# A change to a kernel

A Trainium2 kernel in raw Bass. Each change is traced through the code before it is run; then its result is given, and at the end why.

## The inputs

From the reference program:

~~~python
kernel_name = 'mk_gps_d1_gnn_r8_9b73bc'
~~~

The reference program's inputs, by name, type and shape:

~~~text
x: float32 [1250, 512]
src: int32 [21250]
dst: int32 [21250]
L0_gnn_gate_W: float32 [512, 4]
L0_gnn_gate_b: float32 [4]
L0_gnn_Wl: float32 [4, 2, 512, 512]
L0_gnn_bl: float32 [4, 2, 512]
L0_gnn_Wr: float32 [4, 2, 512, 512]
L0_mix_w_qkv: float32 [512, 1536]
L0_mix_w_out: float32 [512, 512]
L0_mix_b_out: float32 [512]
L0_ffn_gate_w: float32 [16, 512]
L0_ffn_expert_bias: float32 [16]
L0_ffn_shared_gate_up: float32 [1024, 512]
L0_ffn_shared_down: float32 [512, 512]
L0_ffn_expert_gate_up: float32 [16, 1024, 512]
L0_ffn_expert_down: float32 [16, 512, 512]
~~~

## The kernel

This version passes the check below. Parts that the changes do not touch are left out, as marked.

~~~python
import math
from contextlib import ExitStack
import concourse.bass as bass
from concourse import mybir
from concourse.alu_op_type import AluOpType as ALU
F32, F32R, BF16 = mybir.dt.float32, mybir.dt.float32r, mybir.dt.bfloat16
I16, I32, U32 = mybir.dt.int16, mybir.dt.int32, mybir.dt.uint32
ACT = mybir.ActivationFunctionType
AX = mybir.AxisListType
P = 128
N, D, E = 1250, 512, 21250
NT = math.ceil(N / P)
NP = NT * P
LAST = N - (NT - 1) * P
KD = D // P
CHUNKS = [(0, 428), (428, 426), (854, 426)]
EPS = 1e-5
ET = math.ceil(E / P)
EFULL = E // P
ETAIL = E - EFULL * P
WIN = 32
NW = NP // WIN
VISITS = 6
LONG = 3 * NW
ETP = ET + VISITS
KEY = 1312
WC = NT * WIN
PAIR_AFTER_Q = {2 * p + 1: p for p in range(6)}
PAIR_AFTER_KV = {i: 6 + i for i in range(NT)}
PAIR_AFTER_O = {2 * q + 1: 16 + q for q in range(4)}
GE = 4
HP = 4
VW = 130
NE, TOPK, FF = 16, 3, 512
GU = 2 * FF
ROUTED = (TOPK * N + NE * P) // P
TILES = NT + ROUTED
ROW = 528
GCOL, SCOL, TCOL = D, D + 4, D + 8
WB = GU // P + D // P
RB = 4
PREP_BANKS = (4, 6, 7)
DUMP = N
def program(nc, x, src, dst, gate_w, gate_b, wl, bl, wr, w_qkv, w_out, b_out, ffn_gate, ffn_bias,
            sh_gu, sh_dn, ex_gu, ex_dn, out):
    ctx = ExitStack()
    base = (nc.sbuf_base + 63) // 64 * 64
    def at(name, shape, dtype, offset):
        return nc.alloc_sbuf_tensor_at(name, shape, dtype, offset=base + offset)
    size = {F32: 4, F32R: 4, BF16: 2, I16: 2, I32: 4, U32: 4}
    place = [0]
    def here(name, shape, dtype):
        n = size[dtype]
        for s in shape[1:]:
            n *= s
        t = at(name, shape, dtype, place[0])
        place[0] += (n + 31) // 32 * 32
        assert base + place[0] <= nc.sbuf_usable_end, (name, place[0])
        return t
    ident = here("ident", [P, P], F32)
    ones_row = here("ones_row", [1, P], F32)
# ... lines 62 to 67 left out
    b1 = here("b1", [P, GE * KD], F32)
    bounds_i = here("bounds_i", [1, 3 * NW + 1], I32)
    ones_r = here("ones_r", [P, 2], F32R)
    fill = here("fill", [P, ROW], F32)
    place[0] = X0 = (place[0] + 255) // 256 * 256
    X = here("X", [P, NT, D], F32)
    XN = here("XN", [P, NT, D], F32)
    XT = here("XT", [P, KD, NP], F32)
    AT = here("AT", [P, NT, NP], I16)
    R0 = place[0]
    XN_L = at("XN_L", [P, NT, D], F32R, X0 + NT * D * 4)
    K = here("K", [P, NT, D], F32)
    V = here("V", [P, NT, HP, VW], F32)
    QT = here("QT", [P, KD, NP], F32)
    W0 = place[0]
    WQKV = here("WQKV", [P, KD, 3 * D], F32)
    WO = at("WO", [P, KD, D], F32, W0)
    expo = [here(f"expo{i}", [P, 512], F32) for i in range(2)]
    KVB = here("KVB", [P, HP, P], F32)
    KSB = here("KSB", [P, HP, P], F32)
# ... lines 88 to 105 left out
    place[0] = R0
# ... lines 107 to 114 left out
    row_f = here("row_f", [1, 3 * NW], F32)
    row_d = here("row_d", [1, NW], F32)
    place[0] = R0
    GT = here("GT", [P, KD, NP], F32)
    XN_H = at("XN_H", [P, NT, D], F32R, place[0])
    HT = here("HT", [P, KD, NP], F32)
    place[0] += 512
    W4 = [here(f"W{n}", [P, KD, D], F32) for n in ("l1", "r1", "l2", "r2")]
    b2 = here("b2", [1, D], F32)
    t1 = [here(f"t1_{i}", [P, D], F32) for i in range(2)]
    GH = here("GH", [P, NT, D], F32R)
    GL = at("GL", [P, NT, D], F32R, X0 + NT * D * 4)
    conv = [here(f"conv{i}", [P, NT, P], F32R) for i in range(2)]
    conv_low = here("conv_low", [P, NT, P], F32R)
    place[0] = X0 + NT * D * 4
    GUW = [here(f"GUW{s}", [P, 2, KD, GU], F32R) for s in "HL"]
    DNW = [here(f"DNW{s}", [P, 2, KD, D], F32R) for s in "HL"]
    raw = here("raw", [P, WB, D], F32)
# ... lines 133 to 146 left out
    XR = here("XR", [P, NT, ROW], F32)
# ... lines 148 to 158 left out
    M = here("M", [P, NT + 1, NE], F32)
# ... lines 160 to 167 left out
    upper = here("upper", [P, P], F32)
    ones2 = here("ones2", [P, P], F32)
    B = [ctx.enter_context(nc.psum_tensor(f"B{i}", [P, 512], F32)) for i in range(8)]
    slots = nc.dram_tensor("slots", [(TILES + 1) * P, ROW], F32, kind="Internal").ap()
    def sem(name):
        return ctx.enter_context(nc.semaphore(name))
    ready = {n: sem(n) for n in (
# ... lines 175 to 178 left out
        "at_pe", "den_done", "at_done", "o_pe", "o_done", "mix_setup",
        "hot_ready", "lhot_ready", "long_pe", "long_done", "at_ready", "win_pe", "win_done",
        "xn_h", "xn_l", "conv_done", "conv_l", "ag_low_pe", "ag_pe", "ag_inv", "ag_scaled", "ag_tpe", "ag_done",
        "h_pe", "h_done", "g_pe", "g_h", "g_done", "e_pe", "e_scaled", "e_gated", "e_done", "e_chain",
        "f_var", "f_std", "f_xn", "f_tpe", "f_tdone", "f_lg", "f_aff", "f_sel", "f_rank", "f_slots",
        "fill_made", "f_consts", "f_filled", "f_small", "f_placed", "f_shared", "f_base", "fgt_pe", "fgt_done",
        "prep_pe", "prep_h", "prep_l", "xg_in", "xt_tpe", "xt_h", "xt_l", "gate_pe", "up_pe",
        "sig_done", "hid_done", "h_tpe", "ht_h", "ht_l", "dn_pe", "y_done", "y_added", "y_free", "meta_done",
        "t_chain", "xg_read", "f_nt", "waited",
    )}
    w_in = [sem(f"w_in{i}") for i in range(4)]
    raw_in = [sem(f"raw_in{i}") for i in range(WB // RB)]
    S = ready
    block = ctx.enter_context(nc.Block())
    def cols(n):
        return slice(n * P, (n + 1) * P)
    def wait_first(eng, name, value):
        eng.wait_ge(S[name], value)
        eng.sem_inc(S["waited"], 1)
    def bank4(b):
        return B[b][:, :].rearrange("p (k n) -> p k n", k=KD)
    def experts(eng, tile):
        eng.wait_ge(S["f_nt"], 1)
        with eng.Fori(0, NE) as e:
            n = eng.value_load(nt_i[0:1, bass.ds(e, 1)], min_val=1, max_val=NT)
            tile(e, True)
            with eng.If(n > 1):
                with eng.Fori(1, n):
                    tile(e, False)
        n = eng.value_load(nt_i[0:1, NE:NE + 1], min_val=1, max_val=NT)
        with eng.Fori(0, n):
            tile(None, False)
    @block.sync
    def _(sp):
# ... lines 213 to 225 left out
        per = 8
# ... lines 227 to 230 left out
        sp.wait_ge(S["k_pe"], NT)
        sp.wait_ge(S["v_pe"], NT)
        sp.dma_start(WO[:, :, :], w_out.rearrange("(k p) n -> p k n", p=P)).then_inc(S["wqkv_in"], 16)
        mats = [wl[:, 0], wr[:, 0], wl[:, 1], wr[:, 1]]
        sp.wait_ge(S["o_pe"], NT)
        with sp.Fori(0, GE) as e:
            for m, (freed, per) in enumerate((("h_pe", 12), ("h_pe", 12), ("g_pe", NT), ("e_pe", NT))):
                sp.wait_ge(S[freed], e * per + 1)
                sp.dma_start(W4[m][:, :, :], mats[m][bass.ds(e, 1)].rearrange("o (k p) n -> p (o k) n", p=P)).then_inc(w_in[m], 16)
            sp.dma_start(b2[:, :], bl[bass.ds(e, 1), 1, :]).then_inc(w_in[3], 16)
        sp.wait_ge(S["e_done"], GE * NT + 2)
        sp.wait_ge(S["conv_done"], (GE + 1) * NT + 2)
        for r in range(WB // RB):
            w = sh_gu[r * RB * P:(r + 1) * RB * P, :] if r < 2 else sh_dn
            sp.dma_start(raw[:, r * RB:(r + 1) * RB, :], w.rearrange("(q p) d -> p q d", p=P)).then_inc(raw_in[r], 16)
# ... lines 246 to 250 left out
        sp.wait_ge(S["f_consts"], 1)
        sp.dma_start(slots[0:NP, :].rearrange("(t p) c -> p t c", p=P), XR[:, :, :]).then_inc(S["f_shared"], 16)
        def raw_blocks(e, r):
            w = ex_gu[bass.ds(e, 1), r * RB * P:(r + 1) * RB * P, :] if r < 2 else ex_dn[bass.ds(e, 1)]
            sp.dma_start(raw[:, r * RB:(r + 1) * RB, :], w.rearrange("o (q p) d -> p (o q) d", p=P)).then_inc(raw_in[r], 16)
# ... lines 256 to 262 left out
        def next_rows():
            g = sp.snap(tile_no, min_val=0, max_val=TILES - 1)
            sp.wait_ge(S["xt_tpe"], g + 1)
            sp.wait_ge(S["xg_read"], g + 1)
            sp.dma_start(xg[:, :], slots[bass.ds(g * P + P, P), :]).then_inc(S["xg_in"], 16)
            sp.reg_add(tile_no, tile_no, 1)
        sp.wait_ge(S["f_nt"], 1)
# ... lines 270 to 291 left out
    def _(pool):
        done = [0]
        def link(ins):
            done[0] += 1
            ins.then_inc(S["pool_chain"], 1)
            pool.wait_ge(S["pool_chain"], done[0])
# ... lines 298 to 301 left out
        link(pool.memset(e_raw[:, :, 1, :], 8191))
        pool.sem_inc(S["edge_fill"], 1)
        link(pool.memset(ones_r[:, :].bitcast(F32), 1.0))
        link(pool.memset(ident[:, :], 0.0))
        link(pool.affine_select(out=ident[:, :], in_=ident[:, :], compare_op=ALU.not_equal, fill=1.0,
                                base=0, pattern=[[-1, P]], channel_multiplier=1))
        link(pool.memset(valid[:, :], 1.0))
        link(pool.affine_select(out=valid[:, :], in_=valid[:, :], compare_op=ALU.is_ge, fill=0.0,
                                base=N - 1, pattern=[[-P, NT]], channel_multiplier=-1))
# ... lines 311 to 323 left out
        for e in range(GE):
            pool.dma_start(b1_rows[e * KD:(e + 1) * KD, :],
                           bl[e, 0].rearrange("(k p) -> k p", p=P)).then_inc(S["small_in"], 16)
        pool.dma_start(gw[:, :, :], gate_w.rearrange("(k p) n -> p k n", p=P)).then_inc(S["small_in"], 16)
        pool.dma_start(gb[:, :], gate_b.partition_broadcast(P)).then_inc(S["small_in"], 16)
# ... lines 329 to 340 left out
        for i in range(NT):
            pool.wait_ge(S["xn_h"], i + 1)
            pool.tensor_tensor(XN_L[:, i, :], XN[:, i, :], XN_H[:, i, :].bitcast(F32), ALU.subtract).then_inc(S["xn_l"], 1)
        pool.sem_inc(S["e_done"], 2)
        with pool.Fori(0, GE) as e:
            for i in range(NT):
                pool.wait_ge(S["e_gated"], e * NT + i + 3)
                pool.tensor_tensor(X[:, i, :], X[:, i, :], t1[i % 2][:, :], ALU.add).then_inc(S["e_done"], 1)
        pool.wait_ge(S["e_done"], GE * NT + 2)
        pool.wait_ge(S["conv_done"], (GE + 1) * NT + 2)
        link(pool.memset(XR[:, :, D:ROW], 0.0))
        pool.memset(XR[:, :, GCOL + TOPK:GCOL + TOPK + 1], 1.0)
        pool.iota(XR[:, :, SCOL + TOPK], pattern=[[P, NT]], base=0, channel_multiplier=1, **imprecise)
# ... lines 354 to 359 left out
        link(pool.affine_select(out=upper[:, :], in_=upper[:, :], compare_op=ALU.is_gt, fill=0.0,
                                base=0, pattern=[[1, P]], channel_multiplier=-1))
# ... lines 362 to 371 left out
        pool.reg_mov(tile_no, 0)
        def tile(scatter=None):
            g = pool.snap(tile_no, min_val=0, max_val=TILES - 1)
            if scatter is not None:
                r = P if scatter < NT - 1 else LAST
                for k in range(TOPK):
                    pool.indirect_dma_start(
                        out=slots, out_offset=bass.IndirectOffsetOnAxis(ap=sl_u[0:r, k, scatter:scatter + 1], axis=0),
                        in_=XR[0:r, scatter, :], in_offset=None).then_inc(S["f_placed"], 16)
            add_rows(g)
            pool.reg_add(tile_no, tile_no, 1)
        def add_rows(g):
            wait_first(pool, "y_done", g + 2)
            pool.indirect_dma_start(
                out=out, out_offset=bass.IndirectOffsetOnAxis(ap=y_tok[:, 0:1], axis=0),
                in_=y[:, :], in_offset=None, compute_op=ALU.add).then_inc(S["y_added"], 16)
            pool.wait_ge(S["y_added"], g * 16 + 16)
            pool.sem_inc(S["y_free"], 1)
# ... lines 390 to 397 left out
        add_rows(pool.snap(tile_no, min_val=NT + NE, max_val=TILES))
    @block.scalar
    def _(act):
# ... lines 401 to 409 left out
        def window_pair(p):
            for w in (2 * p, 2 * p + 1):
                act.wait_ge(S["win_pe"], w + 1)
                act.activation(AT[:, :, w * WIN:(w + 1) * WIN],
                               B[6 + w % 2][:, 0:WC].rearrange("p (a w) -> p a w", a=NT), ACT.Copy).then_inc(S["win_done"], 1)
# ... lines 415 to 422 left out
        for i in range(NT):
# ... lines 424 to 430 left out
            act.activation(V[:, i, :, 0:P], B[4 + i % 2][:, :].rearrange("p (h m) -> p h m", h=HP),
                           ACT.Copy).then_inc(S["v_done"], 1)
            window_pair(PAIR_AFTER_KV[i])
        act.wait_ge(S["kv_pe"], HP)
        for n in range(12):
# ... lines 436 to 439 left out
            else:
                act.wait_ge(S["at_done"], n - 1)
            act.activation(expo[n % 2][:, 0:w], B[2 + n % 2][:, 0:w], ACT.Copy, bias=1e-6).then_inc(S["den_done"], 1)
            if n < NT:
                act.activation(XN_H[:, n, :], XN[:, n, :], ACT.Copy).then_inc(S["xn_h"], 1)
        for i in sorted(PAIR_AFTER_O):
            window_pair(PAIR_AFTER_O[i])
        act.wait_ge(S["at_ready"], 1)
        for i in range(2):
            act.activation(conv[i][:, :, :], AT[:, :, cols(i)], ACT.Copy).then_inc(S["conv_done"], 1)
        for i in range(NT):
            act.wait_ge(S["ag_inv"], i + 1)
            if i >= 2:
                act.wait_ge(S["ag_tpe"], i - 1)
            act.activation(t1[i % 2][:, :], B[4 + i % 2][:, :], ACT.Copy, scale=inv_nat[:, i:i + 1]).then_inc(S["ag_scaled"], 1)
            act.activation(conv[i % 2][:, :, :], AT[:, :, cols((i + 2) % NT)], ACT.Copy).then_inc(S["conv_done"], 1)
        act.wait_ge(S["ag_tpe"], NT)
        act.sem_inc(S["h_done"], 2)
        act.wait_ge(S["small_in"], 16 * (GE + 3))
        with act.Fori(0, GE) as e:
            for n in range(12):
                (c, w), j = CHUNKS[n // KD], n % KD
                wait_first(act, "h_pe", e * 12 + n + 2)
                act.activation(HT[:, j, c:c + w], B[n % 2][:, 0:w], ACT.Relu,
                               bias=b1[:, bass.ds(e * KD + j, 1)]).then_inc(S["h_done"], 1)
            for i in range(NT):
                act.wait_ge(S["g_pe"], e * NT + i + 2)
                act.activation(GH[:, i, :], B[2 + i % 2][:, :], ACT.Copy).then_inc(S["g_h"], 1)
            for i in range(NT):
                act.wait_ge(S["e_pe"], e * NT + i + 2)
                act.wait_ge(S["e_done"], e * NT + i + 1)
                act.activation(t1[i % 2][:, :], B[4 + i % 2][:, :], ACT.Copy,
                               scale=inv_nat[:, i:i + 1]).then_inc(S["e_scaled"], 1)
                act.activation(conv[i % 2][:, :, :], AT[:, :, cols((i + 2) % NT)], ACT.Copy).then_inc(S["conv_done"], 1)
        act.wait_ge(S["f_var"], 1)
        act.activation(rstd[:, 1, :], rstd[:, 0, :], ACT.Sqrt).then_inc(S["f_std"], 1)
        act.preload_act_table(ACT.Sigmoid)
        for q in range(WB):
            act.wait_ge(S["prep_pe"], q + 1)
            dest = GUW[0][:, 0, :, cols(q)] if q < GU // P else DNW[0][:, 0, :, cols(q - GU // P)]
            act.activation(dest, bank4(PREP_BANKS[q % 3]), ACT.Copy).then_inc(S["prep_h"], 1)
            if 1 <= q <= NT:
                act.wait_ge(S["f_tpe"], q)
                act.activation(xft[(q - 1) % 2][:, :, :], bank4((q - 1) % 2), ACT.Copy).then_inc(S["f_tdone"], 1)
        act.wait_ge(S["xt_tpe"], 1)
        act.activation(xt[0][:, :, :], bank4(2), ACT.Copy).then_inc(S["xt_h"], 1)
        act.wait_ge(S["f_lg"], NT)
        act.activation(aff[:, :, :], B[3][:, 0:NT * NE].rearrange("p (t e) -> p t e", e=NE),
                       ACT.Sigmoid).then_inc(S["f_aff"], 1)
        def xt_high(n):
            act.wait_ge(S["xt_tpe"], n)
            act.activation(xt[0][:, :, :], bank4(2), ACT.Copy).then_inc(S["xt_h"], 1)
        act.sem_inc(S["y_done"], 1)
        tile_no = act.alloc_register("act_tile")
        act.reg_mov(tile_no, 0)
        def rows(g):
            act.wait_ge(S["dn_pe"], g + 1)
            act.wait_ge(S["meta_done"], g + 2)
            act.wait_ge(S["y_free"], g + 1)
            act.activation(y[:, :], B[5][:, :], ACT.Copy, scale=y_gate[:, 0:1]).then_inc(S["y_done"], 1)
        def tile(e, first):
            g = act.snap(tile_no, min_val=0, max_val=TILES - 1)
            par = None if e is None else (e + 1) & 1
            def blocks(*qs):
                for q in qs if first else ():
                    wait_first(act, "prep_pe", e * WB + (WB + q + 1))
                    if q < GU // P:
                        dest = GUW[0][:, bass.ds(par, 1), :, cols(q)]
                    else:
                        dest = DNW[0][:, bass.ds(par, 1), :, cols(q - GU // P)]
                    act.activation(dest.rearrange("p o k n -> p (o k) n"), bank4(PREP_BANKS[q % 3]),
                                   ACT.Copy).then_inc(S["prep_h"], 1)
# ... lines 512 to 523 left out
        rows(act.snap(tile_no, min_val=NT + NE, max_val=TILES))
    @block.vector
    def _(dve):
        done = [0]
        def link(ins):
            done[0] += 1
            ins.then_inc(S["chain"], 1)
            dve.wait_ge(S["chain"], done[0])
# ... lines 532 to 564 left out
        T = B[2][:, :].rearrange("p (g k t) -> p g k t", g=2, k=2)
# ... lines 566 to 612 left out
        def feature(n, dest, e_tile, bank, exp_sem, done_sem):
            dve.wait_ge(S[exp_sem], n + 1)
            link(dve.tensor_scalar(e_tile, e_tile, 1.0, None, ALU.min))
            dve.scalar_tensor_tensor(dest, bank, 0.0, e_tile, op0=ALU.max, op1=ALU.add).then_inc(S[done_sem], 1)
        def one_hots(slot, v, tile_col, window):
            dve.tensor_scalar(low1[:, slot, v, :], iota_low[:, :], lowT[:, tile_col], None, ALU.is_equal)
            return dve.tensor_scalar(key1[:, slot, v, :], iota_key[:, :], keyT[:, tile_col],
                                     neg_win[:, window], ALU.subtract, ALU.is_equal)
        def hot_pair(p):
            for w in (2 * p, 2 * p + 1):
                lo = dve.value_load(bounds_i[0:1, w:w + 1], min_val=0, max_val=ET - 1)
                if w >= 2:
                    dve.wait_ge(S["win_pe"], w - 1)
                for v in range(VISITS):
                    one_hots(w % 2, v, bass.ds(lo + v, 1), slice(w, w + 1)).then_inc(S["hot_ready"], 1)
# ... lines 628 to 656 left out
        with dve.If(long > 0):
            more = dve.alloc_register("dve_more")
            dve.reg_mov(more, 1)
            with dve.Fori(0, NW) as w:
                at = dve.value_load(bounds_i[0:1, bass.ds(w + NW, 1)], min_val=VISITS, max_val=ETP - 1)
                end = dve.value_load(bounds_i[0:1, bass.ds(w + 2 * NW, 1)], min_val=VISITS, max_val=ETP - 1)
                with dve.If(end > at):
                    with dve.Fori(at, end) as t:
                        m = dve.snap(more, min_val=1, max_val=NW * ET)
                        one_hots(0, 0, bass.ds(t, 1), bass.ds(w, 1)).then_inc(S["lhot_ready"], 1)
                        dve.wait_ge(S["long_pe"], m)
                        part = AT[:, :, bass.ds(w * WIN, WIN)]
# ... lines 669 to 673 left out
        def low_counts(n, i):
            with dve.If(long > 0):
                dve.wait_ge(S["conv_done"], n + 1)
                dve.wait_ge(S["ag_low_pe"], n + 1)
                dve.tensor_tensor(conv_low[:, :, :], AT[:, :, cols(i)], conv[i % 2][:, :, :].bitcast(F32), ALU.subtract)\
                    .then_inc(S["conv_l"], 1)
        for i in range(NT):
            low_counts(i, i)
            dve.wait_ge(S["ag_pe"], i + 1)
            link(dve.tensor_scalar(inv_nat[:, i:i + 1], B[2 + i % 2][:, 0:1], 1.0, None, ALU.max))
            dve.reciprocal(inv_nat[:, i:i + 1], inv_nat[:, i:i + 1]).then_inc(S["ag_inv"], 1)
            if i >= 1:
                dve.wait_ge(S["ag_tpe"], i)
                dve.tensor_copy(GT[:, :, cols(i - 1)], bank4((i - 1) % 2)).then_inc(S["ag_done"], 1)
        dve.wait_ge(S["ag_tpe"], NT)
        dve.tensor_copy(GT[:, :, cols(NT - 1)], bank4((NT - 1) % 2)).then_inc(S["ag_done"], 1)
        dve.sem_inc(S["g_done"], 2)
        dve.sem_inc(S["e_gated"], 2)
        with dve.Fori(0, GE) as e:
            for i in range(NT):
                dve.wait_ge(S["g_h"], e * NT + i + 1)
                dve.tensor_tensor(GL[:, i, :], B[2 + i % 2][:, :], GH[:, i, :].bitcast(F32), ALU.subtract).then_inc(S["g_done"], 1)
            for i in range(NT):
                low_counts(e * NT + (i + NT), i)
                dve.wait_ge(S["e_scaled"], e * NT + i + 1)
                dve.tensor_tensor(t1[i % 2][:, :], t1[i % 2][:, :], B[6 + i % 2][:, :], ALU.add).then_inc(S["e_chain"], 1)
                dve.wait_ge(S["e_chain"], e * NT + i + 1)
                dve.tensor_scalar(t1[i % 2][:, :], t1[i % 2][:, :], 0.0,
                                  coef[:, i, bass.ds(e, 1)], ALU.max, ALU.mult).then_inc(S["e_gated"], 1)
        dve.wait_ge(S["e_done"], GE * NT + 2)
        normalise(XR, "f_var", "f_std", "f_xn")
        def low_part(dest_l, dest_h, bank, done_sem):
            return dve.tensor_tensor(dest_l, bank, dest_h.bitcast(F32), ALU.subtract).then_inc(S[done_sem], 1)
        dve.wait_ge(S["fgt_pe"], 1)
        dve.tensor_copy(fgT[:, :, :], B[2][:, 0:KD * NE].rearrange("p (k e) -> p k e", e=NE)).then_inc(S["fgt_done"], 1)
# ... lines 709 to 712 left out
        STEPS = 8
        def gates(n, c):
            def step(k, ins):
                ins.then_inc(S["t_chain"], 1)
                dve.wait_ge(S["t_chain"], c + k)
# ... lines 718 to 789 left out
            def blocks(*qs):
                for q in qs if first else ():
                    dve.wait_ge(S["prep_h"], e * WB + (WB + q + 1))
                    ws, qq = (GUW, q) if q < GU // P else (DNW, q - GU // P)
                    pair = [w[:, bass.ds(par, 1), :, cols(qq)].rearrange("p o k n -> p (o k) n") for w in ws]
                    low_part(pair[1], pair[0], bank4(PREP_BANKS[q % 3]), "prep_l")
# ... lines 796 to 818 left out
    def _(pe):
        def product(bank, pairs, start=True, stop=True):
            todo = []
            for a, b in pairs:
                if isinstance(a, tuple):
                    todo += [(a[0], b[0]), (a[0], b[1]), (a[1], b[0])]
                else:
                    todo.append((a, b))
            for n, (a, b) in enumerate(todo):
                last = pe.matmul(bank, a, b, start=start and n == 0, stop=stop and n == len(todo) - 1)
            return last
        pe.wait_ge(S["edge_keys"], 1)
        pe.wait_ge(S["consts"], 1)
        T = B[2][:, :].rearrange("p (g k t) -> p g k t", g=2, k=2)
# ... lines 833 to 857 left out
        def window_pair(p):
            for w in (2 * p, 2 * p + 1):
                lo_h, b = w % 2, B[6 + w % 2][:, 0:WC]
                if w >= 2:
                    pe.wait_ge(S["win_done"], w - 1)
                for v in range(VISITS):
                    pe.wait_ge(S["hot_ready"], w * VISITS + v + 1)
                    last = pe.matmul(b, low1[:, lo_h, v, :], key1[:, lo_h, v, :], start=v == 0, stop=v == VISITS - 1)
                last.then_inc(S["win_pe"], 1)
# ... lines 867 to 926 left out
        def aggregate(n, i, bank, high, low, ones=None):
            def products(counts, parts, a, stop):
                for part in parts:
                    last = pe.matmul(bank, counts[:, a, :], part[:, a, :], start=False if started else True,
                                     stop=stop and part is parts[-1], skip_group_check=True)
                    started.append(1)
                return last
            started = []
            pe.wait_ge(S["conv_done"], n + 1)
            for a in range(NT - 1):
                products(conv[i % 2], (high, low), a, False)
            with pe.If(long > 0):
                pe.wait_ge(S["conv_l"], n + 1)
                for a in range(NT):
                    last = products(conv_low, (high,), a, False)
                if ones is None:
                    last.then_inc(S["ag_low_pe"], 1)
            if ones is not None:
                for a in range(NT):
                    pe.matmul(ones, conv[i % 2][:, a, :], ones_r[:, :], start=a == 0, stop=False, skip_group_check=True)
                with pe.If(long > 0):
                    for a in range(NT):
                        last = pe.matmul(ones, conv_low[:, a, :], ones_r[:, :], start=False, stop=False,
                                         skip_group_check=True)
                    last.then_inc(S["ag_low_pe"], 1)
            return products(conv[i % 2], (high, low), NT - 1, True)
        def transpose_rows_out(i):
            pe.wait_ge(S["ag_scaled"], i + 1)
            if i >= 2:
                pe.wait_ge(S["ag_done"], i - 1)
            for k in range(KD):
                last = pe.transpose(B[i % 2][:, cols(k)], t1[i % 2][:, cols(k)], ident[:, :])
            last.then_inc(S["ag_tpe"], 1)
        pe.wait_ge(S["xn_l"], NT)
        pe.sem_inc(S["ag_low_pe"], 1)
        for i in range(NT):
            if i < 2:
                pe.wait_ge(S["o_done"], NT - 1 + i)
            else:
                pe.wait_ge(S["ag_scaled"], i - 1)
            aggregate(i, i, B[4 + i % 2][:, :], XN_H, XN_L, ones=B[2 + i % 2][:, 0:2]).then_inc(S["ag_pe"], 1)
            if i >= 1:
                transpose_rows_out(i - 1)
        transpose_rows_out(NT - 1)
        pe.wait_ge(S["ag_done"], NT)
        pe.sem_inc(S["h_pe"], 1)
        pe.sem_inc(S["g_pe"], 1)
        pe.sem_inc(S["e_pe"], 1)
        with pe.Fori(0, GE) as e:
            for m in range(2):
                pe.wait_ge(w_in[m], e * 16 + 16)
            for n in range(12):
                (c, w), j = CHUNKS[n // KD], n % KD
                pe.wait_ge(S["h_done"], e * 12 + n + 1)
                product(B[n % 2][:, 0:w], [(W4[0][:, k, cols(j)], GT[:, k, c:c + w]) for k in range(KD)]
                        + [(W4[1][:, k, cols(j)], XT[:, k, c:c + w]) for k in range(KD)]).then_inc(S["h_pe"], 1)
            pe.wait_ge(S["h_done"], e * 12 + 14)
            pe.wait_ge(w_in[2], e * 16 + 16)
            for i in range(NT):
                pe.wait_ge(S["g_done"], e * NT + i + 1)
                product(B[2 + i % 2][:, :], [(HT[:, k, cols(i)], W4[2][:, k, :]) for k in range(KD)])\
                    .then_inc(S["g_pe"], 1)
            pe.wait_ge(S["g_done"], e * NT + NT + 2)
            pe.wait_ge(w_in[3], e * 32 + 32)
            for i in range(NT):
                pe.wait_ge(S["e_gated"], e * NT + i + 1)
                product(B[6 + i % 2][:, :], [(HT[:, k, cols(i)], W4[3][:, k, :]) for k in range(KD)]
                        + [(ones_row[:, :], b2[:, :])])
                aggregate(e * NT + (i + NT), i, B[4 + i % 2][:, :], GH, GL).then_inc(S["e_pe"], 1)
        pe.wait_ge(S["e_gated"], GE * NT + 2)
        pe.wait_ge(S["f_small"], 32)
        for k in range(KD):
# ... lines 999 to 1002 left out
        def weight_block(q):
            for k in range(KD):
                last = pe.transpose(B[PREP_BANKS[q % 3]][:, cols(k)], raw[:, q, cols(k)], ident[:, :])
            last.then_inc(S["prep_pe"], 1)
        def logits(i):
            pe.wait_ge(S["f_tdone"], i + 1)
            product(B[3][:, i * NE:(i + 1) * NE], [(xft[i % 2][:, k, :], fgT[:, k, :]) for k in range(KD)])\
                .then_inc(S["f_lg"], 1)
# ... lines 1011 to 1022 left out
        def transpose_rows(n):
            pe.wait_ge(S["xg_in"], n * 16)
            for k in range(KD):
                last = pe.transpose(B[2][:, cols(k)], xg[:, cols(k)], ident[:, :])
            last.then_inc(S["xt_tpe"], 1)
# ... lines 1028 to 1036 left out
        def split_product(bank, rows, weights, after):
            for k in range(KD):
                for n, (a, b) in enumerate(((0, 0), (0, 1), (1, 0))):
                    last = pe.matmul(bank, rows[a][:, k, :], weights[b](k), start=k == 0 and n == 0,
                                     stop=k == KD - 1 and n == 2)
                if k < KD - 1:
                    after(k)
            return last
        def down(g, after=lambda k: None):
            pe.wait_ge(S["ht_l"], g + 1)
            pe.wait_ge(S["y_done"], g + 1)
            par = pe.snap(previous, min_val=0, max_val=1)
            split_product(B[5][:, :], ht, [lambda k, w=w: w[:, bass.ds(par, 1), k, :].rearrange("p o n -> p (o n)")
                                           for w in DNW], after).then_inc(S["dn_pe"], 1)
            after(KD - 1)
# ... lines 1052 to 1055 left out
            def block(q):
                if first:
                    if q % RB == 0:
                        pe.wait_ge(raw_in[q // RB], e * 16 + 32)
                    pe.wait_ge(S["prep_l"], e * WB + (WB + q - 2))
                    weight_block(q)
# ... lines 1062 to 1079 left out
        down(pe.snap(tile_no, min_val=NT + NE, max_val=TILES))
    ctx.close()
_INS = ["x", "src", "dst", "L0_gnn_gate_W", "L0_gnn_gate_b", "L0_gnn_Wl", "L0_gnn_bl", "L0_gnn_Wr",
        "L0_mix_w_qkv", "L0_mix_w_out", "L0_mix_b_out", "L0_ffn_gate_w", "L0_ffn_expert_bias",
        "L0_ffn_shared_gate_up", "L0_ffn_shared_down", "L0_ffn_expert_gate_up", "L0_ffn_expert_down"]
def kernel(**inputs):
# ... lines 1086 to 1090 left out
    for name in _INS:
        a = np.ascontiguousarray(inputs[name])
        arrays[f"in_{name}"] = a
        args.append(nc.dram_tensor(f"in_{name}", a.shape, mybir.dt.from_np(a.dtype), kind="ExternalInput").ap())
    args.append(nc.dram_tensor("out_rows", (N + P, D), F32, kind="ExternalOutput").ap())
# ... lines 1096 to 1099 left out
~~~

## The check

Each version is built for the chip and then run in the instruction-level simulator with its race detector on. The run must end, and the outputs must be finite and agree with the reference within bounds. A version can fail by a data race, a semaphore race, a deadlock, NaN or inf, wrong values, a read of memory that it has not written, or a refusal by the build. The simulator fills memory that was never written with NaN and refuses most reads of bytes that still belong to an earlier tile.

## Change 1, to the kernel above

~~~diff
--- before.py
+++ after.py
@@ -15,6 +15,11 @@
 KD = D // P
 CHUNKS = [(0, 428), (428, 426), (854, 426)]
 EPS = 1e-5
+CW = CHUNKS[0][1]
+STEPS1 = len(CHUNKS) * 2 * KD
+RING = 4
+GRING = 3
+SLAB = (("WH", D), ("WL", D), ("XH", CW), ("XL", CW))
 ET = math.ceil(E / P)
 EFULL = E // P
 ETAIL = E - EFULL * P
@@ -68,6 +73,7 @@
     b1 = here("b1", [P, GE * KD], F32)
     bounds_i = here("bounds_i", [1, 3 * NW + 1], I32)
     ones_r = here("ones_r", [P, 2], F32R)
+    ones_k = here("ones_k", [1, P], F32R)
     fill = here("fill", [P, ROW], F32)
     place[0] = X0 = (place[0] + 255) // 256 * 256
     X = here("X", [P, NT, D], F32)
@@ -115,17 +121,28 @@
     row_f = here("row_f", [1, 3 * NW], F32)
     row_d = here("row_d", [1, NW], F32)
     place[0] = R0
-    GT = here("GT", [P, KD, NP], F32)
     XN_H = at("XN_H", [P, NT, D], F32R, place[0])
     HT = here("HT", [P, KD, NP], F32)
-    place[0] += 512
-    W4 = [here(f"W{n}", [P, KD, D], F32) for n in ("l1", "r1", "l2", "r2")]
-    b2 = here("b2", [1, D], F32)
-    t1 = [here(f"t1_{i}", [P, D], F32) for i in range(2)]
     GH = here("GH", [P, NT, D], F32R)
     GL = at("GL", [P, NT, D], F32R, X0 + NT * D * 4)
+    W = at("W", [P, 2, 2, KD, D], F32, place[0])
+    WR = here("WR", [P, 2, 2, KD, D], F32R)
+    b2 = [here(f"b2{s}", [1, D], t) for s, t in (("", F32), ("H", F32R), ("L", F32R))]
+    t1 = [here(f"t1_{i}", [P, D], F32) for i in range(2)]
+    conv0 = place[0]
     conv = [here(f"conv{i}", [P, NT, P], F32R) for i in range(2)]
     conv_low = here("conv_low", [P, NT, P], F32R)
+    graw = [here(f"graw{i}", [P, CW], F32) for i in range(GRING)]
+    slabs0 = place[0]
+    place[0] = conv0
+    slabs = [None, None] + [[here(f"slab{s}{i}", [P, n], F32R) for s, n in SLAB] for i in (2, 3)]
+    assert place[0] <= slabs0 - GRING * CW * 4 and slabs0 + 2 * (2 * D + 2 * CW) * 4 <= nc.sbuf_usable_end - base
+    place[0] = slabs0
+    slabs[0:2] = [[here(f"slab{s}{i}", [P, n], F32R) for s, n in SLAB] for i in (0, 1)]
+    place[0] = slabs0
+    hs = [[here(f"hs{s}{i}", [P, KD, P], F32R) for s in "HL"] for i in range(2)]
+    place[0] = slabs0
+    g_out = [here(f"g_out{i}", [P, KD, P], F32) for i in range(2)]
     place[0] = X0 + NT * D * 4
     GUW = [here(f"GUW{s}", [P, 2, KD, GU], F32R) for s in "HL"]
     DNW = [here(f"DNW{s}", [P, 2, KD, D], F32R) for s in "HL"]
@@ -168,6 +185,7 @@
     upper = here("upper", [P, P], F32)
     ones2 = here("ones2", [P, P], F32)
     B = [ctx.enter_context(nc.psum_tensor(f"B{i}", [P, 512], F32)) for i in range(8)]
+    gt = nc.dram_tensor("gt", [KD, P, NP], F32, kind="Internal").ap()
     slots = nc.dram_tensor("slots", [(TILES + 1) * P, ROW], F32, kind="Internal").ap()
     def sem(name):
         return ctx.enter_context(nc.semaphore(name))
@@ -179,14 +197,16 @@
         "at_pe", "den_done", "at_done", "o_pe", "o_done", "mix_setup",
         "hot_ready", "lhot_ready", "long_pe", "long_done", "at_ready", "win_pe", "win_done",
         "xn_h", "xn_l", "conv_done", "conv_l", "ag_low_pe", "ag_pe", "ag_inv", "ag_scaled", "ag_tpe", "ag_done",
-        "h_pe", "h_done", "g_pe", "g_h", "g_done", "e_pe", "e_scaled", "e_gated", "e_done", "e_chain",
+        "w1_in", "wl2_in", "wr2_in", "b2_in", "b2_split", "slab_h", "slab_l", "l1_pe", "w2_h", "w2_l",
+        "hs_h", "hs_l", "h_done", "g_pe", "g_h", "g_done", "e_pe", "e_scaled", "e_gated", "e_done", "e_chain",
         "f_var", "f_std", "f_xn", "f_tpe", "f_tdone", "f_lg", "f_aff", "f_sel", "f_rank", "f_slots",
         "fill_made", "f_consts", "f_filled", "f_small", "f_placed", "f_shared", "f_base", "fgt_pe", "fgt_done",
         "prep_pe", "prep_h", "prep_l", "xg_in", "xt_tpe", "xt_h", "xt_l", "gate_pe", "up_pe",
         "sig_done", "hid_done", "h_tpe", "ht_h", "ht_l", "dn_pe", "y_done", "y_added", "y_free", "meta_done",
         "t_chain", "xg_read", "f_nt", "waited",
     )}
-    w_in = [sem(f"w_in{i}") for i in range(4)]
+    gt_out = [sem(f"gt_out{i}") for i in range(2)]
+    g_in = [sem(f"g_in{i}") for i in range(GRING)]
     raw_in = [sem(f"raw_in{i}") for i in range(WB // RB)]
     S = ready
     block = ctx.enter_context(nc.Block())
@@ -195,6 +215,12 @@
     def wait_first(eng, name, value):
         eng.wait_ge(S[name], value)
         eng.sem_inc(S["waited"], 1)
+    def hs_free(e, u):
+        if u < 2:
+            return "l1_pe", e * STEPS1 + (RING + STEPS1)
+        if u < NT + 2:
+            return "g_pe", e * NT + (u + 1)
+        return "e_pe", e * NT + (u - NT)
     def bank4(b):
         return B[b][:, :].rearrange("p (k n) -> p k n", k=KD)
     def experts(eng, tile):
@@ -231,15 +257,41 @@
         sp.wait_ge(S["k_pe"], NT)
         sp.wait_ge(S["v_pe"], NT)
         sp.dma_start(WO[:, :, :], w_out.rearrange("(k p) n -> p k n", p=P)).then_inc(S["wqkv_in"], 16)
-        mats = [wl[:, 0], wr[:, 0], wl[:, 1], wr[:, 1]]
+        def first_weights(e, half):
+            for m, t in enumerate((wl, wr)):
+                sp.dma_start(W[:, bass.ds(half, 1), m].rearrange("p o k n -> p (o k) n"),
+                             t[bass.ds(e, 1), 0].rearrange("o (k p) n -> p (o k) n", p=P)).then_inc(S["w1_in"], 16)
+        def second_weights(t, e, half, name):
+            sp.dma_start(W[:, bass.ds(half, 1), 1].rearrange("p o k n -> p (o k) n"),
+                         t[bass.ds(e, 1), 1].rearrange("o (k p) n -> p (o k) n", p=P)).then_inc(S[name], 16)
         sp.wait_ge(S["o_pe"], NT)
-        with sp.Fori(0, GE) as e:
-            for m, (freed, per) in enumerate((("h_pe", 12), ("h_pe", 12), ("g_pe", NT), ("e_pe", NT))):
-                sp.wait_ge(S[freed], e * per + 1)
-                sp.dma_start(W4[m][:, :, :], mats[m][bass.ds(e, 1)].rearrange("o (k p) n -> p (o k) n", p=P)).then_inc(w_in[m], 16)
-            sp.dma_start(b2[:, :], bl[bass.ds(e, 1), 1, :]).then_inc(w_in[3], 16)
+        first_weights(0, 0)
+        for i in range(NT):
+            sp.wait_ge(S["ag_done"], i + 1)
+            sp.dma_start(gt[:, :, cols(i)].rearrange("k p n -> p k n"), g_out[i % 2][:, :, :]).then_inc(gt_out[i % 2], 16)
+        for t in gt_out:
+            sp.wait_ge(t, 16 * NT // 2)
+        def expert_loads(e, last):
+            half = e & 1
+            for n in range(KD * len(CHUNKS)):
+                (c, w), k = CHUNKS[n // KD], n % KD
+                if n == GRING:
+                    wait_first(sp, "e_pe", e * NT + 1)
+                    second_weights(wl, e, (e + 1) & 1, "wl2_in")
+                    sp.dma_start(b2[0][:, :], bl[bass.ds(e, 1), 1, :]).then_inc(S["b2_in"], 16)
+                before = (n - GRING) // KD * 2 * KD + (n - GRING) % KD
+                wait_first(sp, "slab_l", e * STEPS1 + (STEPS1 + before + 1))
+                sp.dma_start(graw[n % GRING][:, 0:w], gt[k, :, c:c + w]).then_inc(g_in[n % GRING], 16)
+            wait_first(sp, "slab_l", e * STEPS1 + 2 * STEPS1)
+            second_weights(wr, e, half, "wr2_in")
+            if not last:
+                wait_first(sp, "g_pe", e * NT + (NT + 2))
+                first_weights(e + 1, (e + 1) & 1)
+        with sp.Fori(0, GE - 1) as e:
+            expert_loads(e, False)
+        expert_loads(GE - 1, True)
         sp.wait_ge(S["e_done"], GE * NT + 2)
-        sp.wait_ge(S["conv_done"], (GE + 1) * NT + 2)
+        sp.wait_ge(S["conv_done"], (GE + 1) * NT)
         for r in range(WB // RB):
             w = sh_gu[r * RB * P:(r + 1) * RB * P, :] if r < 2 else sh_dn
             sp.dma_start(raw[:, r * RB:(r + 1) * RB, :], w.rearrange("(q p) d -> p q d", p=P)).then_inc(raw_in[r], 16)
@@ -302,6 +354,7 @@
         link(pool.memset(e_raw[:, :, 1, :], 8191))
         pool.sem_inc(S["edge_fill"], 1)
         link(pool.memset(ones_r[:, :].bitcast(F32), 1.0))
+        link(pool.memset(ones_k[:, :].bitcast(F32), 1.0))
         link(pool.memset(ident[:, :], 0.0))
         link(pool.affine_select(out=ident[:, :], in_=ident[:, :], compare_op=ALU.not_equal, fill=1.0,
                                 base=0, pattern=[[-1, P]], channel_multiplier=1))
@@ -347,7 +400,7 @@
                 pool.wait_ge(S["e_gated"], e * NT + i + 3)
                 pool.tensor_tensor(X[:, i, :], X[:, i, :], t1[i % 2][:, :], ALU.add).then_inc(S["e_done"], 1)
         pool.wait_ge(S["e_done"], GE * NT + 2)
-        pool.wait_ge(S["conv_done"], (GE + 1) * NT + 2)
+        pool.wait_ge(S["conv_done"], (GE + 1) * NT)
         link(pool.memset(XR[:, :, D:ROW], 0.0))
         pool.memset(XR[:, :, GCOL + TOPK:GCOL + TOPK + 1], 1.0)
         pool.iota(XR[:, :, SCOL + TOPK], pattern=[[P, NT]], base=0, channel_multiplier=1, **imprecise)
@@ -452,25 +505,68 @@
             if i >= 2:
                 act.wait_ge(S["ag_tpe"], i - 1)
             act.activation(t1[i % 2][:, :], B[4 + i % 2][:, :], ACT.Copy, scale=inv_nat[:, i:i + 1]).then_inc(S["ag_scaled"], 1)
-            act.activation(conv[i % 2][:, :, :], AT[:, :, cols((i + 2) % NT)], ACT.Copy).then_inc(S["conv_done"], 1)
+            if i + 2 < NT:
+                act.activation(conv[i % 2][:, :, :], AT[:, :, cols(i + 2)], ACT.Copy).then_inc(S["conv_done"], 1)
         act.wait_ge(S["ag_tpe"], NT)
-        act.sem_inc(S["h_done"], 2)
+        for t in gt_out:
+            act.wait_ge(t, 16 * NT // 2)
         act.wait_ge(S["small_in"], 16 * (GE + 3))
+        def h_tile(e, u):
+            wait_first(act, *hs_free(e, u))
+            act.activation(hs[u % 2][0][:, :, :], HT[:, :, cols(u % NT)], ACT.Copy).then_inc(S["hs_h"], 1)
         with act.Fori(0, GE) as e:
-            for n in range(12):
-                (c, w), j = CHUNKS[n // KD], n % KD
-                wait_first(act, "h_pe", e * 12 + n + 2)
-                act.activation(HT[:, j, c:c + w], B[n % 2][:, 0:w], ACT.Relu,
-                               bias=b1[:, bass.ds(e * KD + j, 1)]).then_inc(S["h_done"], 1)
+            half = act.snap(e & 1, min_val=0, max_val=1)
+            other = act.snap((e + 1) & 1, min_val=0, max_val=1)
+            def relu(c):
+                wait_first(act, "l1_pe", e * STEPS1 + (RING + (c + 1) * 2 * KD))
+                at0, w = CHUNKS[c]
+                for j in range(KD):
+                    act.activation(HT[:, j, at0:at0 + w], B[4 * (c % 2) + j][:, 0:w], ACT.Relu,
+                                   bias=b1[:, bass.ds(e * KD + j, 1)]).then_inc(S["h_done"], 1)
+            act.wait_ge(S["w1_in"], e * 32 + 32)
+            act.wait_ge(S["e_pe"], e * NT + 1)
+            for n in range(STEPS1):
+                (c, w), k = CHUNKS[n // (2 * KD)], n % (2 * KD)
+                wh, _, xh, _ = slabs[n % RING]
+                wait_first(act, "l1_pe", e * STEPS1 + (n + 1))
+                act.activation(wh[:, :], W[:, bass.ds(half, 1), k // KD, k % KD, :].rearrange("p o n -> p (o n)"), ACT.Copy)
+                if k < KD:
+                    g = n // (2 * KD) * KD + k
+                    act.wait_ge(g_in[g % GRING], e * (16 * KD * len(CHUNKS) // GRING) + 16 * (g // GRING + 1))
+                    source = graw[g % GRING][:, 0:w]
+                else:
+                    source = XT[:, k - KD, c:c + w]
+                act.activation(xh[:, 0:w], source, ACT.Copy).then_inc(S["slab_h"], 1)
+                if n // (2 * KD) > 0 and k == 2:
+                    relu(n // (2 * KD) - 1)
+                if n == STEPS1 // 2 + KD:
+                    wait_first(act, "wl2_in", e * 16 + 16)
+                    act.activation(WR[:, bass.ds(other, 1), 0].rearrange("p o k n -> p (o k) n"),
+                                   W[:, bass.ds(other, 1), 1].rearrange("p o k n -> p (o k) n"), ACT.Copy).then_inc(S["w2_h"], 1)
+                    act.wait_ge(S["b2_in"], e * 16 + 16)
+                    act.activation(b2[1][:, :], b2[0][:, :], ACT.Copy).then_inc(S["w2_h"], 1)
+            relu(2)
+            act.wait_ge(S["h_done"], e * 12 + 12)
+            h_tile(e, 0)
             for i in range(NT):
-                act.wait_ge(S["g_pe"], e * NT + i + 2)
-                act.activation(GH[:, i, :], B[2 + i % 2][:, :], ACT.Copy).then_inc(S["g_h"], 1)
+                h_tile(e, i + 1)
+                act.wait_ge(S["g_pe"], e * NT + (i + 3))
+                act.activation(GH[:, i, :], B[4 + i % 2][:, :], ACT.Copy).then_inc(S["g_h"], 1)
+                if i < 2:
+                    act.activation(conv[i][:, :, :], AT[:, :, cols(i)], ACT.Copy).then_inc(S["conv_done"], 1)
+                if i == 4:
+                    wait_first(act, "wr2_in", e * 16 + 16)
+                    act.activation(WR[:, bass.ds(half, 1), 0].rearrange("p o k n -> p (o k) n"),
+                                   W[:, bass.ds(half, 1), 1].rearrange("p o k n -> p (o k) n"), ACT.Copy).then_inc(S["w2_h"], 1)
             for i in range(NT):
+                if i + 1 < NT:
+                    h_tile(e, NT + i + 1)
                 act.wait_ge(S["e_pe"], e * NT + i + 2)
                 act.wait_ge(S["e_done"], e * NT + i + 1)
-                act.activation(t1[i % 2][:, :], B[4 + i % 2][:, :], ACT.Copy,
+                act.activation(t1[i % 2][:, :], B[2 + i % 2][:, :], ACT.Copy,
                                scale=inv_nat[:, i:i + 1]).then_inc(S["e_scaled"], 1)
-                act.activation(conv[i % 2][:, :, :], AT[:, :, cols((i + 2) % NT)], ACT.Copy).then_inc(S["conv_done"], 1)
+                if i + 2 < NT:
+                    act.activation(conv[i % 2][:, :, :], AT[:, :, cols(i + 2)], ACT.Copy).then_inc(S["conv_done"], 1)
         act.wait_ge(S["f_var"], 1)
         act.activation(rstd[:, 1, :], rstd[:, 0, :], ACT.Sqrt).then_inc(S["f_std"], 1)
         act.preload_act_table(ACT.Sigmoid)
@@ -677,23 +773,55 @@
                 dve.wait_ge(S["ag_low_pe"], n + 1)
                 dve.tensor_tensor(conv_low[:, :, :], AT[:, :, cols(i)], conv[i % 2][:, :, :].bitcast(F32), ALU.subtract)\
                     .then_inc(S["conv_l"], 1)
+        def rows_out(i):
+            dve.wait_ge(S["ag_tpe"], i + 1)
+            if i >= 2:
+                dve.wait_ge(gt_out[i % 2], 16 * (i // 2))
+            dve.tensor_copy(g_out[i % 2][:, :, :], bank4(i % 2)).then_inc(S["ag_done"], 1)
         for i in range(NT):
             low_counts(i, i)
             dve.wait_ge(S["ag_pe"], i + 1)
             link(dve.tensor_scalar(inv_nat[:, i:i + 1], B[2 + i % 2][:, 0:1], 1.0, None, ALU.max))
             dve.reciprocal(inv_nat[:, i:i + 1], inv_nat[:, i:i + 1]).then_inc(S["ag_inv"], 1)
             if i >= 1:
-                dve.wait_ge(S["ag_tpe"], i)
-                dve.tensor_copy(GT[:, :, cols(i - 1)], bank4((i - 1) % 2)).then_inc(S["ag_done"], 1)
-        dve.wait_ge(S["ag_tpe"], NT)
-        dve.tensor_copy(GT[:, :, cols(NT - 1)], bank4((NT - 1) % 2)).then_inc(S["ag_done"], 1)
+                rows_out(i - 1)
+        rows_out(NT - 1)
         dve.sem_inc(S["g_done"], 2)
         dve.sem_inc(S["e_gated"], 2)
+        dve.sem_inc(S["slab_l"], STEPS1)
+        def rest(dest, source, high):
+            return dve.tensor_tensor(dest, source, high.bitcast(F32), ALU.subtract)
+        def second_rest(half, n):
+            dve.wait_ge(S["w2_h"], n)
+            place = [t[:, bass.ds(half, 1), m].rearrange("p o k n -> p (o k) n") for t, m in ((WR, 1), (W, 1), (WR, 0))]
+            rest(*place).then_inc(S["w2_l"], 1)
+        def h_tile(e, u):
+            dve.wait_ge(S["hs_h"], e * (2 * NT) + (u + 1))
+            rest(hs[u % 2][1][:, :, :], HT[:, :, cols(u % NT)], hs[u % 2][0][:, :, :]).then_inc(S["hs_l"], 1)
         with dve.Fori(0, GE) as e:
+            half = dve.snap(e & 1, min_val=0, max_val=1)
+            other = dve.snap((e + 1) & 1, min_val=0, max_val=1)
+            for n in range(STEPS1):
+                (c, w), k = CHUNKS[n // (2 * KD)], n % (2 * KD)
+                wh, wlo, xh, xlo = slabs[n % RING]
+                dve.wait_ge(S["slab_h"], e * STEPS1 + (n + 1))
+                rest(wlo[:, :], W[:, bass.ds(half, 1), k // KD, k % KD, :].rearrange("p o n -> p (o n)"), wh[:, :])
+                source = graw[(n // (2 * KD) * KD + k) % GRING][:, 0:w] if k < KD else XT[:, k - KD, c:c + w]
+                rest(xlo[:, 0:w], source, xh[:, 0:w]).then_inc(S["slab_l"], 1)
+                if n == STEPS1 // 2 + KD:
+                    second_rest(other, e * 3 + 1)
+                    dve.wait_ge(S["w2_h"], e * 3 + 2)
+                    rest(b2[2][:, :], b2[0][:, :], b2[1][:, :]).then_inc(S["w2_l"], 1)
+            h_tile(e, 0)
             for i in range(NT):
+                h_tile(e, i + 1)
                 dve.wait_ge(S["g_h"], e * NT + i + 1)
-                dve.tensor_tensor(GL[:, i, :], B[2 + i % 2][:, :], GH[:, i, :].bitcast(F32), ALU.subtract).then_inc(S["g_done"], 1)
+                rest(GL[:, i, :], B[4 + i % 2][:, :], GH[:, i, :]).then_inc(S["g_done"], 1)
+                if i == 4:
+                    second_rest(half, e * 3 + 3)
             for i in range(NT):
+                if i + 1 < NT:
+                    h_tile(e, NT + i + 1)
                 low_counts(e * NT + (i + NT), i)
                 dve.wait_ge(S["e_scaled"], e * NT + i + 1)
                 dve.tensor_tensor(t1[i % 2][:, :], t1[i % 2][:, :], B[6 + i % 2][:, :], ALU.add).then_inc(S["e_chain"], 1)
@@ -968,31 +1096,49 @@
             if i >= 1:
                 transpose_rows_out(i - 1)
         transpose_rows_out(NT - 1)
+        def parts(a, b):
+            return (a[0], b[0]), (a[0], b[1]), (a[1], b[0])
         pe.wait_ge(S["ag_done"], NT)
-        pe.sem_inc(S["h_pe"], 1)
-        pe.sem_inc(S["g_pe"], 1)
+        pe.sem_inc(S["l1_pe"], RING)
+        pe.sem_inc(S["g_pe"], 2)
         pe.sem_inc(S["e_pe"], 1)
         with pe.Fori(0, GE) as e:
-            for m in range(2):
-                pe.wait_ge(w_in[m], e * 16 + 16)
-            for n in range(12):
-                (c, w), j = CHUNKS[n // KD], n % KD
-                pe.wait_ge(S["h_done"], e * 12 + n + 1)
-                product(B[n % 2][:, 0:w], [(W4[0][:, k, cols(j)], GT[:, k, c:c + w]) for k in range(KD)]
-                        + [(W4[1][:, k, cols(j)], XT[:, k, c:c + w]) for k in range(KD)]).then_inc(S["h_pe"], 1)
-            pe.wait_ge(S["h_done"], e * 12 + 14)
-            pe.wait_ge(w_in[2], e * 16 + 16)
+            half = pe.snap(e & 1, min_val=0, max_val=1)
+            other = pe.snap((e + 1) & 1, min_val=0, max_val=1)
+            pe.wait_ge(S["e_gated"], e * NT + 2)
+            for n in range(STEPS1):
+                chunk, k = n // (2 * KD), n % (2 * KD)
+                c, w = CHUNKS[chunk]
+                whi, wlo, xhi, xlo = slabs[n % RING]
+                if chunk == 2 and k == 0:
+                    pe.wait_ge(S["h_done"], e * 12 + 4)
+                pe.wait_ge(S["slab_l"], e * STEPS1 + (STEPS1 + n + 1))
+                for j in range(KD):
+                    for m, (a, b) in enumerate(parts((whi[:, cols(j)], wlo[:, cols(j)]), (xhi[:, 0:w], xlo[:, 0:w]))):
+                        last = pe.matmul(B[4 * (chunk % 2) + j][:, 0:w], a, b, start=k == 0 and m == 0,
+                                         stop=k == 2 * KD - 1 and m == 2)
+                last.then_inc(S["l1_pe"], 1)
+            def with_weights(bank, u, which, stop):
+                pe.wait_ge(S["hs_l"], e * (2 * NT) + (u + 1))
+                for k in range(KD):
+                    rows = [t[:, k, :] for t in hs[u % 2]]
+                    weights = [WR[:, bass.ds(which, 1), m, k, :].rearrange("p o n -> p (o n)") for m in range(2)]
+                    for m, (a, b) in enumerate(parts(rows, weights)):
+                        last = pe.matmul(bank, a, b, start=k == 0 and m == 0, stop=stop and k == KD - 1 and m == 2)
+                return last
+            pe.wait_ge(S["h_done"], e * 12 + 8)
+            pe.wait_ge(S["w2_l"], e * 3 + 1)
             for i in range(NT):
                 pe.wait_ge(S["g_done"], e * NT + i + 1)
-                product(B[2 + i % 2][:, :], [(HT[:, k, cols(i)], W4[2][:, k, :]) for k in range(KD)])\
-                    .then_inc(S["g_pe"], 1)
+                with_weights(B[4 + i % 2][:, :], i, other, True).then_inc(S["g_pe"], 1)
             pe.wait_ge(S["g_done"], e * NT + NT + 2)
-            pe.wait_ge(w_in[3], e * 32 + 32)
+            pe.wait_ge(S["w2_l"], e * 3 + 3)
             for i in range(NT):
                 pe.wait_ge(S["e_gated"], e * NT + i + 1)
-                product(B[6 + i % 2][:, :], [(HT[:, k, cols(i)], W4[3][:, k, :]) for k in range(KD)]
-                        + [(ones_row[:, :], b2[:, :])])
-                aggregate(e * NT + (i + NT), i, B[4 + i % 2][:, :], GH, GL).then_inc(S["e_pe"], 1)
+                with_weights(B[6 + i % 2][:, :], NT + i, half, False)
+                for m in range(2):
+                    pe.matmul(B[6 + i % 2][:, :], ones_k[:, :], b2[1 + m][:, :], start=False, stop=m == 1)
+                aggregate(e * NT + (i + NT), i, B[2 + i % 2][:, :], GH, GL).then_inc(S["e_pe"], 1)
         pe.wait_ge(S["e_gated"], GE * NT + 2)
         pe.wait_ge(S["f_small"], 32)
         for k in range(KD):
~~~

### Trace

1. The hunks in order.
- Constants CW=428, STEPS1=24, RING=4, GRING=3, SLAB.
- `ones_k` [1,P] F32R is added, with a pool memset.
- The layout drops GT and moves XN_H to R0. It adds W/WR (aliases), b2/b2H/b2L, graw, slabs, hs and g_out. conv and GH move.
- DRAM `gt` is added.
- Semaphores w1_in to hs_l, gt_out[2] and g_in[3] replace h_pe and w_in. `hs_free` is new.
- sp: weight, gt and graw loads. pool/sp: the conv_done total becomes (GE+1)*NT.
- act: slab highs, relu, h_tile, conv, GH on B4/5, t1 from B2/3.
- dve: rows_out, lows, second_rest.
- pe: 24-step first layer on B0-7, second layer from hs and WR.

2. Layout, bytes from R0. HT (and XN_H) 0-20480, GH to 40960, W to 73728, three b2 to 79872, t1 to 83968. conv runs to 94208, conv_low to 99328, and graw (3×1728) to 104512 = slabs0. A slab set is 2048+2048+1728+1728 = 7552. Sets 2 and 3 end at 99072, below graw; sets 0 and 1 end at 119616. The assert agrees: 99072 <= 104512-5136.

3. Does the space fit? X, XN, XT and AT take 20480×3+25600 = 87040, so the end is X0+206656. The printed part of X0 is 512+512+64+512+32+512+2112 = 4256, giving 210912 plus lines 62-67. Against 212992 usable (224-16 KiB) about 2080 bytes remain for those lines, the base and rounding to 256. The total cannot be formed from the printed lines, and no overflow is shown.

4. New overlaps with the attention phase: K 0-20480, V to 41280, QT to 61760, WQKV to 86336, expo to 90432, KVB and KSB to 94528.
- XN_H now lands on K. act writes it after `act.wait_ge(S["kv_pe"], HP)`, the last visible K product.
- `first_weights(0, 0)` fills 40960-57344, V's tail and QT, as soon as o_pe reaches NT. The output projection follows every QT product on PE.
- conv now covers expo, KVB and KSB. act first passes win_pe for the pairs after O, then at_ready. Those windows need hot_ready from DVE and come after KVB reads on PE.

Aliases in lines 88-105 are left out and not guessed at.

5. gt path. rows_out(2) waits gt_out[0] >= 16, the store of tile 0; tile 9 waits gt_out[1] >= 64. sp waits both at 80 before any graw load. act does too before slab 0, which lies over g_out. The Trainium skill's page "DMA: Bandwidth & Descriptors" says a partial count shows nothing and wants one semaphore per in-flight slot; the parity pair obeys it. The shape [P,KD,P] matches `"k p n -> p k n"`, and gt[k,:,c:c+w] is [P,w].

6. graw ring. For n=0, before = -1*8+1 = -7, so slab_l >= 24e+18: the previous expert's step 17, which is its load 9 in slot 0. For n=3 the value is 24e+25, step 0. For n=11, g=8 is step 16, value 24e+41. DVE's initial 24 lets e=0 start. Each slot receives four loads, 64 per expert, matching `e * (16 * KD * len(CHUNKS) // GRING)`. A slot is refilled only after act and DVE have both read it.

7. Slab ring. Step n waits l1_pe >= 24e+n+1. With base 4 that means step n-4 is finished: n=0 passes at 4e-base, n=4 needs 5, n=23 needs 24. The increment sits on xh alone. Is wh covered? The skill page on PSUM says ScalarE and VectorE queues are strict FIFO, and both writes are on act ahead of one increment; DVE only starts after it. wlo and xlo follow the same form toward PE, and those two DVE instructions do not consume each other's output.

8. Do slabs 2/3 clash with conv? act waits `e_pe >= e*NT+1`, so all earlier aggregates are over; for e=0 ag_tpe NT covers them. Back the other way, conv[0] is written after relu(2) has seen l1_pe 24e+28. Clear in both directions.

9. PSUM. Chunk 0 uses B0-3, chunk 1 B4-7, chunk 2 B0-3. PE's e_gated >= e*NT+2 says t1 from B2/3 and the DVE reads of B6/7 are done. Chunk 2 waits h_done 12e+4, after relu(0). The g products on B4/5 wait 12e+8, after relu(1), while relu(2) reads B0-3. Aggregates in B2/3 follow relu(2) through act's h_done 12e+12, h_tile and hs_l. Every group has its own bank, so no start flag clears another partial sum; the two bias matmuls use start=False on the same bank.

10. hs buffers. u=0,1 wait all 24 steps. u=2 needs g_pe 10e+3, base 2, tile 0; u=11 needs 10e+12, tile 9. u=12 needs e_pe 10e+2, base 1, tile 0; u=19 needs 10e+9, tile 7. Each is exactly tile u-2.

11. Weights, e=0. l1/r1 occupy half 0. l2 goes to W[1,1], its high to WR[1,0], its low over the raw data by DVE after the high. Step 23 frees half 0: wr2 waits slab_l 48 and goes to W[0,1], high to WR[0,0]. The next l1/r1 go to half 1 after g_pe 12, all ten g products. For e=1, l2 goes to half 0 after e_pe 11, all of wr2's readers. w2_h and w2_l rise by 3 per expert: 1, 2, 3 match the waits. w1_in 32e+32 needs both loads, and b2 is reloaded only after e_pe 10e+1.

12. Deadlock? sp issues l2 at n==3 before waiting for step 0. relu(0) comes at n=10, before act's n=20 needs PE step 16, which needs h_done 4. At i=4 act waits wr2_in, which needs only slab_l 48. In the last loop act's h_tile(NT+i+1) needs tile i-1, and DVE waits on that before low_counts(i), which PE tile i may need. No cycle appears.

13. Counts elsewhere. conv_done is 2+8 before the experts and 2+8 per expert, total 50 = (GE+1)*NT, and n+1 in aggregate agrees. PE's h_done base was removed with the waits that needed it. g_h uses base 2 in `i + 3`.

14. Operands. All fp32r matmul inputs are written as F32R by act or DVE, except ones_k, which is filled through a bitcast like ones_r; 1.0 is exact. Widths 428, 426 and 512 are even. Three-term products keep high×high plus both cross terms, so precision should hold.

15. No fault was found. The riskiest new access is the slab/conv overlay, closed by `act.wait_ge(S["e_pe"], e * NT + 1)`. The remaining risk is in the hidden SBUF lines: space near the limit and aliases under XN_H. The forecast is a pass.

Verdict before the run: it passes the check (chance of passing: 78 in 100).

### Result

The version passed the check.

## Why change 1 passed

A near version failed with a semaphore race:

~~~text
SemaphoreRace: DVE (I-5434) waits for semaphore $158 gt_out >= 16, which can be met by SP (I-216) (incremented it to 16) and also by SP (I-218) (incremented it to 32): on hardware the wait may pass after either.
~~~

From that version to this one (the hunks that bear on the fault; 2 others are left out):

~~~diff
--- before.py
+++ after.py
@@ -198,5 +198,5 @@
         "hot_ready", "lhot_ready", "long_pe", "long_done", "at_ready", "win_pe", "win_done",
         "xn_h", "xn_l", "conv_done", "conv_l", "ag_low_pe", "ag_pe", "ag_inv", "ag_scaled", "ag_tpe", "ag_done",
-        "w1_in", "wl2_in", "wr2_in", "b2_in", "b2_split", "gt_out", "g_in", "slab_h", "slab_l", "l1_pe", "w2_h", "w2_l",
+        "w1_in", "wl2_in", "wr2_in", "b2_in", "b2_split", "slab_h", "slab_l", "l1_pe", "w2_h", "w2_l",
         "hs_h", "hs_l", "h_done", "g_pe", "g_h", "g_done", "e_pe", "e_scaled", "e_gated", "e_done", "e_chain",
         "f_var", "f_std", "f_xn", "f_tpe", "f_tdone", "f_lg", "f_aff", "f_sel", "f_rank", "f_slots",
@@ -206,4 +206,6 @@
         "t_chain", "xg_read", "f_nt", "waited",
     )}
+    gt_out = [sem(f"gt_out{i}") for i in range(2)]
+    g_in = [sem(f"g_in{i}") for i in range(GRING)]
     raw_in = [sem(f"raw_in{i}") for i in range(WB // RB)]
     S = ready
@@ -267,6 +269,7 @@
         for i in range(NT):
             sp.wait_ge(S["ag_done"], i + 1)
-            sp.dma_start(gt[:, :, cols(i)].rearrange("k p n -> p k n"), g_out[i % 2][:, :, :]).then_inc(S["gt_out"], 16)
-        sp.wait_ge(S["gt_out"], 16 * NT)
+            sp.dma_start(gt[:, :, cols(i)].rearrange("k p n -> p k n"), g_out[i % 2][:, :, :]).then_inc(gt_out[i % 2], 16)
+        for t in gt_out:
+            sp.wait_ge(t, 16 * NT // 2)
         def expert_loads(e, last):
             half = e & 1
@@ -506,5 +509,6 @@
                 act.activation(conv[i % 2][:, :, :], AT[:, :, cols(i + 2)], ACT.Copy).then_inc(S["conv_done"], 1)
         act.wait_ge(S["ag_tpe"], NT)
-        act.wait_ge(S["gt_out"], 16 * NT)
+        for t in gt_out:
+            act.wait_ge(t, 16 * NT // 2)
         act.wait_ge(S["small_in"], 16 * (GE + 3))
         def h_tile(e, u):
@@ -773,5 +777,5 @@
             dve.wait_ge(S["ag_tpe"], i + 1)
             if i >= 2:
-                dve.wait_ge(S["gt_out"], 16 * (i - 1))
+                dve.wait_ge(gt_out[i % 2], 16 * (i // 2))
             dve.tensor_copy(g_out[i % 2][:, :, :], bank4(i % 2)).then_inc(S["ag_done"], 1)
         for i in range(NT):
~~~

The place most easily broken is reuse of the two `g_out` buffers, where DVE must know that one particular store has finished reading. `dve.wait_ge(gt_out[i % 2], 16 * (i // 2))` holds because stores alternate between two semaphores. At i=2 the wait is gt_out[0] >= 16. The only other early store, tile 1, raises gt_out[1]. Tile 2's store needs ag_done 3, which `rows_out(2)` gives only after its wait, so nothing else can raise gt_out[0]. Tile 9 likewise waits gt_out[1] >= 64, met by the stores of tiles 1, 3, 5 and 7; the next store there is tile 9's own, which needs ag_done 10.

The near version put all ten stores on one gt_out and waited 16*(i-1). At i=2 that is the message's `gt_out >= 16`. sp issues tile 1's store after ag_done 2, without waiting for tile 0's, so both can be in flight. I-216 and I-218, likely those two stores, can each meet the wait. Waits for the whole total, there 16 * NT and here 80 per semaphore, need every store and are unambiguous.

The rule is in the message and on the Trainium skill's DMA page, which wants one semaphore per in-flight slot. That page measured the early pass on trn2; this kernel was not run on a chip.

The trace in hindsight. The forecast was right. Step 5 decided it: it names the parity pair, computes 16 for tile 2 and 64 for tile 9, and cites the slot rule.

Step 7 is false at "n=0 passes at 4e-base": the wait is l1_pe >= 24e+1, met by the base 4 only for e=0. Step 13 is false at "g_h uses base 2": the base belongs to g_pe, and g_h has none. It is also loose at "PE's h_done base": the base served PE's waits, but the removed `sem_inc` was act's. Step 14 is false at "by act or DVE, except ones_k": pool writes XN_L and ones_r too.

Steps 3 and 4 rested on left-out lines for space and attention-phase aliases; the pass settles both for the build and simulator.

To carry over. When a change recycles buffers through DMAs that can be in flight together, check for each wait for a partial count that every increment it does not count is ordered after the wait or after the increments it counts, as one semaphore per buffer gives here. A wait for the total of all stores is not exposed in this way.
